# Two cross-attention layers with top-1 and top-2 routed expert feed-forward

A Trainium2 kernel in raw Bass, and a series of changes to it. Each change is traced through the code, then its result is given.

The kernel keeps 2048 tokens in `X` as 16 chunks of 128 rows and runs two layers, each a cross-attention step followed by a routed feed-forward over 8 experts. Each engine has a `Queue` whose counted instructions increment one semaphore and whose DMAs increment others, so a token is a pair of semaphore and count, and `on` adds a wait only where the queue has not already waited that far. The routers normalise rows, transpose them on the tensor engine into `PB[4]` and `PB[5]` alternately (in layer 1 through `turn`), and scatter the rows to DRAM by expert. `experts` then streams one expert's weights per 128-row tile into `WS[0]` and `WS[1]` in turn, with loads on `sp`, matmuls on `pe`, and activations and copies on `ac` and `ve`. Buffers such as `Z0`, `Z1` and `WS` are reused across phases, and the token waits, together with each queue's own order, keep those uses apart.

## The inputs

The reference program's inputs, by name, type and shape:

~~~text
x: float32 [1, 2048, 256]
ctx_2048: float32 [1, 1601, 512]
mask_BxS2_if0: int32 [1, 1601]
mask_BxS2_ik0: int32 [1, 1601]
g_xattn: float32 [2]
g_ffn: float32 [2]
L0_xattn_W_in: float32 [256, 256]
L0_xattn_b_in: float32 [256]
L0_xattn_g_res: float32 [256]
L0_xattn_g_init: float32 [512]
L0_ffn_router_w: float32 [256, 8]
L0_ffn_router_b: float32 [8]
L0_ffn_w1: float32 [8, 256, 2048]
L0_ffn_w2: float32 [8, 1024, 256]
L1_xattn_b: float32 [1]
L1_ffn_rw1: float32 [256, 1024]
L1_ffn_rb1: float32 [1024]
L1_ffn_rw2: float32 [1024, 8]
L1_ffn_rb2: float32 [8]
L1_ffn_w1: float32 [8, 256, 1024]
L1_ffn_b1: float32 [8, 1024]
L1_ffn_w2: float32 [8, 1024, 256]
L1_ffn_b2: float32 [8, 256]
~~~

## The kernel

This version passes the check below. Parts that the changes do not touch are left out, as marked.

~~~python
from contextlib import ExitStack
import numpy as np
import concourse.bass as bass
from concourse import mybir
F32 = mybir.dt.float32
F32R = mybir.dt.float32r
I32 = mybir.dt.int32
U32 = mybir.dt.uint32
BF16 = mybir.dt.bfloat16
ALU = mybir.AluOpType
ACT = mybir.ActivationFunctionType
AX = mybir.AxisListType
P = 128
D = 256
T = 2048
NC = T // P
S2 = 1601
NK = 13
REM = S2 - 12 * P
E = 8
FF = 1024
NT0 = T // P + E - 1
NT1 = 2 * T // P + E - 1
EPS = 1e-5
MASKED = -1e30
BEYOND = -3e38
C_ID, C_L, C_L2, C_U, C_ONE = 0, 128, 256, 384, 512
C_SEG, C_IO8, C_IOT, C_TP, C_SEG16 = 640, 896, 904, 944, 960
C_PAD = 1088
C_N = 1089
SMN = 2600
# ... lines 32 to 51 left out
class Queue:
    def __init__(self, sem):
        self.sem, self.n, self.ops, self.seen = sem, 0, [], {}
    def do(self, make, count=True):
        if count:
            self.n += 1
            self.ops.append(lambda e: make(e).then_inc(self.sem, 1))
            return (self.sem, self.n)
        self.ops.append(make)
        return None
    def on(self, *tokens):
        for token in tokens:
            if token is None:
                continue
            sem, n = token
            if self.seen.get(sem.name, 0) < n:
                self.seen[sem.name] = n
                self.ops.append(lambda e, sem=sem, n=n: e.wait_ge(sem, n))
    def dma(self, dsem, make):
        dsem.n += 16
        self.ops.append(lambda e: make(e).then_inc(dsem.sem, 16))
        return (dsem.sem, dsem.n)
    def play(self, e):
        for op in self.ops:
            op(e)
class DmaSem:
    def __init__(self, sem):
        self.sem, self.n = sem, 0
def build(nc, cst, x, ctx_2048, plen, kmask, g_xattn, g_ffn, W_in, b_in, g_res, g_init, rw0, rb0, w01, w02,
          att_b, rw1, rb1, rw2, rb2, w11, b11, w12, b12, out):
    es = ExitStack()
    with es:
        def sb(name, shape, dt=F32):
            return es.enter_context(nc.sbuf_tensor(name, shape, dt))[:, :]
        def queue(name):
            return Queue(es.enter_context(nc.semaphore(name)))
        def dsem(name):
            return DmaSem(es.enter_context(nc.semaphore(name)))
        sp, pe, ac, ve, po = (queue(n) for n in ("q_sp", "q_pe", "q_ac", "q_ve", "q_po"))
        X = sb("X", [P, NC * D]).rearrange("p (c d) -> p c d", d=D)
        WS = [sb(f"WS{i}", [P, 6144]) for i in range(2)]
        KS = sb("KS", [P, E * NK * P], F32R).rearrange("p (h k) -> p h k", h=E)
        V = sb("V", [P, NK * D]).rearrange("p (c d) -> p c d", d=D)
        Z0 = sb("Z0", [P, 4096])
        Z1 = sb("Z1", [P, 4096])
        QS = [sb(f"QS{i}", [P, 2048], F32R).rearrange("p (h q) -> p h q", h=4) for i in range(2)]
        AK = [sb(f"AK{i}", [P, 1024], F32R).rearrange("p (h c) -> p h c", h=8) for i in range(2)]
        AU = [sb(f"AU{i}", [P, 512], F32R).rearrange("p (h c) -> p h c", h=4) for i in range(2)]
        MBH = sb("MBH", [P, 2 * NK], F32R)
        CT = sb("CT", [P, C_N])
        SM = sb("SM", [P, SMN])
        SI = sb("SI", [P, 128], I32)
        CK = Z1[:, 0:NK * D].rearrange("p (c d) -> p c d", d=D)
        PQ = es.enter_context(nc.psum_tensor("PQ", [P, 2048], F32))[:, :]
        PB = [PQ[:, 512 * i:512 * i + 512] for i in range(4)]
        PB += [es.enter_context(nc.psum_tensor(f"PB{i}", [P, 512], F32))[:, :] for i in range(4, 8)]
        def scratch(name, rows):
            return nc.dram_tensor(name, [rows, D], F32, kind="Internal").ap()
        dep_d, xs0, ys0, xs1, ys1 = (scratch(n, r) for n, r in (
            ("dep_d", NK * P), ("xs0", NT0 * P), ("ys0", NT0 * P), ("xs1", NT1 * P), ("ys1", NT1 * P)))
        at = [0]
        def sm(n):
            at[0] += n
            assert at[0] <= SMN, at[0]
            return SM[:, at[0] - n:at[0]]
# ... lines 117 to 127 left out
        mxx, sc7 = sm(80), sm(280)
        plugi, posi, eidi, ntii, mski = SI[:, 0:16], SI[:, 16:48], SI[:, 48:88], SI[:, 88:96], SI[:, 96:109]
        d_c, d_s, d_p, d_k, d_v, d_x = (dsem(n) for n in ("d_c", "d_s", "d_p", "d_k", "d_v", "d_x"))
        Win = Z0[:, 0:512].rearrange("p (k n) -> p k n", k=2)
        gIB, bIB = Z0[:, 512:768], Z0[:, 768:1024]
        U3 = [Z0[:, 1024 + 256 * i:1280 + 256 * i] for i in range(3)]
        DR = [Z0[:, 1792 + 256 * i:2048 + 256 * i] for i in range(2)]
        junk = Z0[:, 2304:2304 + 1602]
        plrow = WS[0][0:1, 0:1601].bitcast(I32)
        plf = WS[0][0:1, 1602:3204]
        cum = WS[0][0:1, 3204:4806]
        lz = WS[0][0:1, 4806:4816]
        rowt = Z0[0:1, 2304:2304 + 1601]
        def load(q, d, dst, src):
            return q.dma(d, lambda e: e.dma_start(dst, src))
        load(sp, d_p, plrow, plen)
        for c in range(0, NC, 4):
            t_x = load(sp, d_x, X[:, c:c + 4, :], x[c * P:(c + 4) * P, :].rearrange("(c p) d -> p c d", p=P))
        t_mz = ve.do(lambda e: e.memset(CK[:, 12, :], 0.0))
        t_vz = ve.do(lambda e: e.memset(V[:, 12, :], 0.0))
        t_p = (d_p.sem, 16)
        load(ac, d_c, CT, cst)
        t_c = (d_c.sem, 16)
        load(ac, d_k, CK[:, 0:12, :], ctx_2048[0:12 * P, 0:D].rearrange("(c p) d -> p c d", p=P))
        ac.on(t_mz, t_vz)
        load(ac, d_k, CK[0:REM, 12, :], ctx_2048[12 * P:S2, 0:D])
        load(ac, d_k, V[:, 0:12, :], ctx_2048[0:12 * P, D:2 * D].rearrange("(c p) d -> p c d", p=P))
        load(ac, d_k, V[0:REM, 12, :], ctx_2048[12 * P:S2, D:2 * D])
        t_k = load(ac, d_k, mski, kmask)
        load(sp, d_s, gIB, g_init[:, 0:D].partition_broadcast(P))
        load(sp, d_s, bIB, b_in.partition_broadcast(P))
        load(sp, d_s, Win, W_in.rearrange("(k p) n -> p k n", p=P))
        load(sp, d_s, gres, g_res)
        load(sp, d_s, gates[:, 0:2], g_xattn.partition_broadcast(P))
        load(sp, d_s, gates[:, 2:4], g_ffn.partition_broadcast(P))
        load(sp, d_s, attb, att_b.partition_broadcast(P))
        load(sp, d_s, rw0s.rearrange("p (k n) -> p k n", k=2), rw0.rearrange("(k p) n -> p k n", p=P))
        load(sp, d_s, rb0s, rb0.partition_broadcast(P))
        load(sp, d_s, rb1s, rb1)
        load(sp, d_s, rw2s.rearrange("p (k n) -> p k n", k=8), rw2.rearrange("(k p) n -> p k n", p=P))
        t_s = load(sp, d_s, rb2s, rb2.partition_broadcast(P))
        zero = WS[1][:, 3072:5120]
        t_z = po.do(lambda e: e.memset(zero, 0.0))
        po.do(lambda e: e.memset(nh, -0.5))
        d_z = dsem("d_z")
        ac.on(t_z)
        for buf, nt in ((xs0, NT0), (xs1, NT1)):
            v = buf.rearrange("(p r) d -> p (r d)", p=P)
            for r in range(0, nt, 8):
                k = min(8, nt - r)
                t_zero = load(ac, d_z, v[:, r * D:(r + k) * D], zero[:, 0:k * D])
        for t in AK + AU:
# ... lines 180 to 191 left out
        def link(q, make):
            t = q.do(make)
            q.on(t)
            return t
# ... lines 196 to 218 left out
        ve.on(t_k)
        ac.on(t_k, t_mz, t_vz)
        for c in range(NK):
            ac.do(lambda e, c=c: e.activation(PB[4][:, 0:D], CK[:, c, :], ACT.Square, accum_out=ssk[:, c:c + 1]))
# ... lines 223 to 229 left out
        ve.on(t)
        link(ve, lambda e: e.tensor_scalar(rs, rs, float(np.float32(np.exp(-0.001))), None, ALU.mult))
        d_dr = [dsem(f"d_dr{i}") for i in range(2)]
        t_u, t_sc, t_dr = [], [], []
        def evac_dep(c):
            ve.on(t_sc[c])
            if c >= 2:
                ve.on(t_dr[c - 2])
            t = ve.do(lambda e: e.tensor_tensor(DR[c % 2], PB[6 + c % 2][:, 0:D], bIB, ALU.add))
            sp.on(t)
            t_dr.append(load(sp, d_dr[c % 2], dep_d[c * P:(c + 1) * P, :], DR[c % 2]))
            return t
# ... lines 242 to 259 left out
        def stats(c, after=None):
            ve.on(after)
            t = ve.do(lambda e: e.bn_stats(st6[:, 6 * c:6 * c + 6], X[:, c, :]))
            ve.on(t)
            return ve.do(lambda e: e.bn_aggr(mv[:, 2 * c:2 * c + 2], st6[:, 6 * c:6 * c + 6]))
        mean = mv.rearrange("p (c s) -> p c s", s=2)[:, :, 0]
        var = mv.rearrange("p (c s) -> p c s", s=2)[:, :, 1]
        def inv_std(after):
            ve.on(after)
            t = ve.do(lambda e: e.tensor_scalar(rst, var, EPS, None, ALU.add))
            po.on(t)
            t = po.do(lambda e: e.tensor_tensor(rst, rst, nh, ALU.pow))
            ve.on(t)
            return t
# ... lines 274 to 286 left out
        HIN = [WS[1][:, 256 * i:256 * i + 256] for i in range(4)]
        HT = [WS[1][:, 1024 + 256 * i:1280 + 256 * i] for i in range(4)]
        DG = [WS[1][:, 2048 + 256 * i:2304 + 256 * i] for i in range(4)]
# ... lines 290 to 322 left out
        def cols(v, n):
            return v.rearrange("p (c e) -> p c e", e=n)
        def route(picks, logits_at, rb, nt, after):
            cc = NC * picks
            l3, a3 = cols(lg, E), cols(la, E)
# ... lines 328 to 331 left out
            def pick(k, m):
                link(ve, lambda e: e.tensor_reduce(m, l3, AX.X, ALU.max))
                link(ve, lambda e: e.tensor_tensor(a3, l3, m.unsqueeze(2).broadcast_to([P, NC, E]), ALU.is_lt))
                link(ve, lambda e: e.scalar_tensor_tensor(a3, a3, 100.0, iota, ALU.mult, ALU.add))
                link(ve, lambda e: e.tensor_reduce(tt, a3, AX.X, ALU.min))
                link(ve, lambda e: e.tensor_tensor(oh[:, k * NC:(k + 1) * NC, :], iota,
                                                   tt.unsqueeze(2).broadcast_to([P, NC, E]), ALU.is_equal))
# ... lines 339 to 378 left out
            t_pos = link(ve, lambda e: e.tensor_copy(posi[:, 0:cc], pos[:, 0:cc]))
            b7 = sc7[:, 0:nt * 7].rearrange("p (t e) -> p t e", e=7)
            link(ve, lambda e: e.tensor_tensor(b7, CT[:, C_IOT:C_IOT + nt].unsqueeze(2).broadcast_to([P, nt, 7]),
                                               bi[:, 0:7].unsqueeze(1).broadcast_to([P, nt, 7]), ALU.is_ge))
            link(ve, lambda e: e.tensor_reduce(mxx[:, 0:nt], b7, AX.X, ALU.add))
            t_eid = link(ve, lambda e: e.tensor_copy(eidi[:, 0:nt], mxx[:, 0:nt]))
            return t_pos, t_eid
        def scatter(c, xnt, xs, t_xn, picks, dst, free):
            po.on(t_xn)
            for k in range(picks):
                j = k * NC + c
                t = po.dma(dst, lambda e, j=j: e.indirect_dma_start(
                    xs, bass.IndirectOffsetOnAxis(ap=posi[:, j:j + 1].bitcast(U32), axis=0), xnt, None))
            return t
        XN = [WS[1][:, 256 * i:256 * i + 256] for i in range(4)]
        XT = [WS[1][:, 1024 + 256 * i:1280 + 256 * i] for i in range(4)]
        inv_std(t_st[NC - 1])
        t_xn, t_tr, t_xt, t_mm = {}, {}, {}, {}
        for c in range(NC + 1):
            if c < NC:
                ve.on(t_tr.get(c - 4))
                t_xn[c] = ve.do(lambda e, c=c: e.tensor_scalar(XN[c % 4], X[:, c, :], mean[:, c:c + 1],
                                                               rst[:, c:c + 1], ALU.subtract, ALU.mult))
                pe.on(t_xn[c], t_xt.get(c - 2))
                for k in range(2):
                    t_tr[c] = pe.do(lambda e, c=c, k=k: e.transpose(PB[4 + c % 2][:, k * P:k * P + P],
                                                                    XN[c % 4][:, k * P:k * P + P], ident))
                ac.on(t_tr[c], t_mm.get(c - 4))
                t_xt[c] = ac.do(lambda e, c=c: e.activation(XT[c % 4], PB[4 + c % 2][:, 0:D], ACT.Copy))
# ... lines 408 to 414 left out
        t_pos, t_eid = route(1, PB[6][:, 0:NC * E].rearrange("p (c e) -> p c e", e=E), rb0s, NT0, t_mm[NC - 1])
        d_sc = [dsem(f"d_sc{i}") for i in range(4)]
        t_sct = {}
        po.on(t_pos, t_zero)
        for c in range(NC):
            ve.on(t_tr[NC - 1], t_sct.get(c - 4))
            t = ve.do(lambda e, c=c: e.tensor_scalar(XN[c % 4], X[:, c, :], mean[:, c:c + 1],
                                                     rst[:, c:c + 1], ALU.subtract, ALU.mult))
            t_sct[c] = scatter(c, XN[c % 4], xs0, t, 1, d_sc[c % 4], None)
        t_scat = [t_sct[c] for c in range(NC - 4, NC)]
        ve.on(t_k)
        link(ve, lambda e: e.tensor_scalar(mb[:, 0:NK], mski, -MASKED, MASKED, ALU.mult, ALU.add))
        link(ve, lambda e: e.tensor_scalar(mb[:, 0:NK], mb[:, 0:NK], attb[:, 0:1], None, ALU.add))
        link(ve, lambda e: e.tensor_tensor(mb[:, 12:13], mb[:, 12:13], CT[:, C_PAD:C_PAD + 1], ALU.add))
        link(ve, lambda e: e.tensor_copy(MBH[:, 0:NK], mb))
        t_mbh = link(ve, lambda e: e.tensor_tensor(MBH[:, NK:2 * NK], mb, MBH[:, 0:NK].bitcast(F32), ALU.subtract))
        link(ve, lambda e: e.tensor_copy(ssk, mski))
        t = link(ve, lambda e: e.tensor_reduce(flag[:, 0:1], ssk, AX.X, ALU.max))
        pe.on(t)
# ... lines 434 to 438 left out
        ve.on(t)
        t_flag = link(ve, lambda e: e.tensor_scalar(flag[:, 2:3], PB[4][:, 0:1], 32.0 ** -0.5, None, ALU.mult))
        t_kst, t_kev = {}, []
        def keys_a(c):
            a = AK[c % 2]
            k3 = CK[:, c, :].rearrange("p (h d) -> p h d", h=E)
            ve.on(t_kst.get(c - 2), t_au, t_mbh)
            t = ve.do(lambda e: e.tensor_copy(a[:, :, 0:32], k3))
            ve.do(lambda e: e.tensor_copy(a[:, :, 32:64], k3))
            for j, o in ((0, 96), (1, 98)):
                ve.do(lambda e, j=j, o=o: e.tensor_copy(
                    a[:, :, o:o + 1],
                    MBH[:, j * NK + c:j * NK + c + 1].bitcast(F32).unsqueeze(1).broadcast_to([P, E, 1])))
            ve.on(t)
            return ve.do(lambda e: e.tensor_tensor(a[:, :, 64:96], k3, a[:, :, 0:32].bitcast(F32), ALU.subtract))
        t_trf = [t_flag, t_flag]
        trn = [0]
        def turn(ins, after, evac, free=None):
            j = trn[0] % 2
            trn[0] += 1
            bank = PB[4 + j]
            pe.on(*after, t_trf[j])
            for i, v in enumerate(ins):
                t = pe.do(lambda e, i=i, v=v: e.transpose(bank[:, i * P:i * P + P], v, ident), count=i == len(ins) - 1)
            t_trf[j] = evac(bank, t)
            return t, t_trf[j]
        d_w1 = [dsem(f"d_w1{i}") for i in range(2)]
        d_w2 = [dsem(f"d_w2{i}") for i in range(2)]
        d_b = [dsem(f"d_b{i}") for i in range(2)]
        d_xl = [dsem(f"d_xl{i}") for i in range(2)]
        d_y = [dsem(f"d_y{i}") for i in range(2)]
        FXL = [Z0[:, 256 * i:256 * i + 256] for i in range(2)]
        FXT = [Z0[:, 512 + 256 * i:768 + 256 * i] for i in range(2)]
        FS = [Z0[:, 1024 + 512 * i:1536 + 512 * i] for i in range(2)]
        FHT = [Z0[:, 2048 + 512 * i:2560 + 512 * i] for i in range(2)]
        FY = [Z0[:, 3072 + 256 * i:3328 + 256 * i] for i in range(2)]
        FB = [Z0[:, 3584 + 256 * i:3840 + 256 * i] for i in range(2)]
        def experts(layer, nt, xs, ys, w_up, w_down, t_ready, extra, t_eid):
            up_n = 2 * FF if layer == 0 else FF
            t_xl, t_xt, t_xtr, t_up, t_s, t_h, t_ht, t_htr, t_dn, t_y, t_yd, t_w = ({} for _ in range(12))
            regs = {}
            sp.on(t_eid)
            def load_w(i):
                sl = i % 2
                sp.on(t_dn.get(2 * (i - 2) + 1))
                def up(e):
                    regs[i] = e.value_load(eidi[0:1, i:i + 1], min_val=0, max_val=E - 1)
                    return e.dma_start(WS[sl][:, 0:2 * up_n].rearrange("p (k n) -> p k n", k=2),
                                       w_up[bass.ds(regs[i] * D, D), :].rearrange("(k p) n -> p k n", p=P))
                def down(e):
                    return e.dma_start(WS[sl][:, 4096:6144].rearrange("p (c n) -> p c n", c=8),
                                       w_down[bass.ds(regs[i] * FF, FF), :].rearrange("(c p) n -> p c n", p=P))
                t_w[i] = [sp.dma(d_w1[sl], up), sp.dma(d_w2[sl], down)]
                if layer == 1:
                    sp.on(t_y.get(i - 2), t_ht.get(2 * (i - 2) + 1))
                    sp.dma(d_b[sl], lambda e: e.dma_start(b1c[sl], b11[bass.ds(regs[i] * P, P), :]))
                    t_w[i].append(sp.dma(d_b[sl], lambda e: e.dma_start(
                        FB[sl], b12[bass.ds(regs[i], 1), :].partition_broadcast(P))))
            def load_x(i):
                sp.on(t_xtr.get(i - 2))
                t_xl[i] = load(sp, d_xl[i % 2], FXL[i % 2], xs[i * P:(i + 1) * P, :])
            def turn_x(i):
                def evac(bank, t):
                    ac.on(t, t_up.get(2 * (i - 2) + 1))
                    return ac.do(lambda e: e.activation(FXT[i % 2], bank[:, 0:D], ACT.Copy))
                t_xtr[i], t_xt[i] = turn([FXL[i % 2][:, k * P:k * P + P] for k in range(2)], [t_xl[i]], evac)
                if i + 2 < nt:
                    load_x(i + 2)
            def up(c):
                i, n = divmod(c, 2)
                w = WS[i % 2][:, 0:2 * up_n].rearrange("p (k n) -> p k n", k=2)
                pe.on(t_xt[i], t_w[i][0], t_h.get(c - 2))
                parts = ((0, n * 512), (1, FF + n * 512)) if layer == 0 else ((0, n * 512),)
                for b, o in parts:
                    for k in range(2):
                        t = pe.do(lambda e, b=b, o=o, k=k: e.matmul(
                            PB[2 * (c % 2) + b], FXT[i % 2][:, k * P:k * P + P], w[:, k, o:o + 512],
                            start=k == 0, stop=k == 1), count=k == 1)
                t_up[c] = t
                a, g = PB[2 * (c % 2)], PB[2 * (c % 2) + 1]
                s = FS[c % 2]
                if layer == 0:
                    ac.on(t, t_htr.get(c - 2))
                    t_s[c] = ac.do(lambda e: e.activation(s, a, ACT.Silu))
                    ve.on(t_s[c])
                    t_h[c] = ve.do(lambda e: e.tensor_tensor(s, s, g, ALU.mult))
                else:
                    ve.on(t, t_htr.get(c - 2))
                    t_h[c] = ve.do(lambda e: e.tensor_copy(s, a))
            def turn_h(c):
                i, n = divmod(c, 2)
                def evac(bank, t):
                    ac.on(t, t_dn.get(c - 2))
                    if layer == 0:
                        return ac.do(lambda e: e.activation(FHT[c % 2], bank, ACT.Copy))
                    ac.on(t_w[i][2])
                    for j in range(4):
                        r = ac.do(lambda e, j=j: e.activation(FHT[c % 2][:, j * P:j * P + P], bank[:, j * P:j * P + P],
                                                              ACT.Silu, bias=b1c[i % 2][:, 4 * n + j:4 * n + j + 1]))
                    return r
                t_htr[c], t_ht[c] = turn([FS[c % 2][:, j * P:j * P + P] for j in range(4)], [t_h[c]], evac)
            def down(c):
                i, n = divmod(c, 2)
                w = WS[i % 2][:, 4096:6144].rearrange("p (c n) -> p c n", c=8)
                y = PB[6 + i % 2][:, 0:D]
                pe.on(t_ht[c], t_w[i][1], t_y.get(i - 2))
                for j in range(4):
                    t_dn[c] = pe.do(lambda e, j=j: e.matmul(y, FHT[c % 2][:, j * P:j * P + P], w[:, 4 * n + j, :],
                                                            start=n == 0 and j == 0, stop=n == 1 and j == 3),
                                    count=j == 3)
                if n == 1:
                    ve.on(t_dn[c], t_yd.get(i - 2))
                    if layer == 0:
                        t_y[i] = ve.do(lambda e: e.tensor_copy(FY[i % 2], y))
                    else:
                        ve.on(t_w[i][2])
                        t_y[i] = ve.do(lambda e: e.tensor_tensor(FY[i % 2], y, FB[i % 2], ALU.add))
                    if i + 2 < nt:
                        load_w(i + 2)
                    sp.on(t_y[i])
                    t_yd[i] = load(sp, d_y[i % 2], ys[i * P:(i + 1) * P, :], FY[i % 2])
            sp.on(*t_ready)
            for i in range(2):
                load_w(i)
                load_x(i)
            turn_x(0)
            for c in range(2 * nt + 2):
                if c < 2 * nt:
                    up(c)
                if 1 <= c <= 2 * nt:
                    turn_h(c - 1)
                if c % 2 == 0 and c // 2 + 1 < nt:
                    turn_x(c // 2 + 1)
                if c >= 2:
                    down(c - 2)
                extra(c)
            return [t_yd[nt - 2], t_yd[nt - 1]], t_dn[2 * nt - 1]
        def keys_b(c, t_a):
            for f in range(2):
                def evac(bank, t, f=f):
                    ac.on(t)
                    return ac.do(lambda e: e.activation(
                        KS[:, 4 * f:4 * f + 4, c * P:c * P + P], bank.rearrange("p (h k) -> p h k", h=4), ACT.Copy))
                t_kst[c], r = turn([AK[c % 2][:, 4 * f + h, :].bitcast(F32) for h in range(4)], [t_a], evac)
            t_kev.append(r)
        def keys(c):
            if c % 2 == 1 and 1 <= c // 2 + 1 <= NK:
                keys_b(c // 2, keys_a(c // 2))
        t_yd, t_last = experts(0, NT0, xs0, ys0, w01, w02,
                               [*t_scat, t_sct[NC - 1], t_pos, t_x1[NC - 1], t_tr[NC - 1], t_pq], keys, t_eid)
        GR = [Z1[:, 256 * i:256 * i + 256] for i in range(8)]
        d_gr = [dsem(f"d_gr{i}") for i in range(8)]
# ... lines 591 to 593 left out
        for c in range(NC):
            po.on(t_x2.get(c - 8))
            t = po.dma(d_gr[c % 8], lambda e, c=c: e.indirect_dma_start(
                GR[c % 8], None, ys0, bass.IndirectOffsetOnAxis(ap=posi[:, c:c + 1].bitcast(U32), axis=0)))
            ve.on(t)
            t_x2[c] = ve.do(lambda e, c=c: e.scalar_tensor_tensor(X[:, c, :], GR[c % 8], pr[:, c:c + 1], X[:, c, :],
# ... lines 600 to 607 left out
        QT = [Z0[:, 2048 + 128 * i:2176 + 128 * i] for i in range(2)]
        REC, OT = Z0[:, 2304:2816], Z0[:, 2816:3328]
        MP = [Z0[:, 3328 + 16 * i:3344 + 16 * i] for i in range(2)]
        MX, NM = Z0[:, 3360:3364], Z0[:, 3364:3368]
        PT = [Z1[:, 1024 * i:1024 * i + 1024] for i in range(4)]
        t_trf[0], t_trf[1] = t_trf
        PIECE = NK * P // 4
        ring = trn
# ... lines 616 to 620 left out
        def maxima(n):
            qg, hf = divmod(n, 2)
            q = QS[n % 2]
            for t4 in range(4):
# ... lines 625 to 631 left out
                t = ve.do(lambda e, c=c, qt=qt: e.tensor_scalar(
                    qt, X[:, c, hf * P:hf * P + P], mean[:, c:c + 1], rst2[:, c:c + 1], ALU.subtract, ALU.mult))
                ve.on(t)
                t = ve.do(lambda e, a=a, q3=q3: e.tensor_copy(a[:, 0:4, 0:32], q3))
# ... lines 636 to 642 left out
                t = ve.do(lambda e, a=a, q3=q3: e.tensor_tensor(a[:, 0:4, 32:64], q3, a[:, 0:4, 0:32].bitcast(F32),
                                                                ALU.subtract))
                def evac(bank, tt_, t4=t4):
                    ve.on(tt_, t_qfree.get(n - 2))
                    return ve.do(lambda e: e.tensor_copy(q[:, :, t4 * P:t4 * P + P],
                                                         bank.rearrange("p (h k) -> p h k", h=4)))
                t_aq[j], t_q = turn([a[:, h, :].bitcast(F32) for h in range(4)], [t], evac)
                yield
                mp = MP[j % 2]
# ... lines 652 to 671 left out
                def evac2(bank, tt_, t4=t4):
                    ve.on(tt_)
                    return ve.do(lambda e: e.tensor_copy(
                        q[96:128, :, t4 * P:t4 * P + P], bank[96:128, :].rearrange("p (h k) -> p h k", h=4)))
                t_aut[j], t_qs[n] = turn([au[:, h, :].bitcast(F32) for h in range(4)], [t], evac2)
                yield
        t_bank = [None, None]
# ... lines 679 to 681 left out
        def attend(n, side):
# ... lines 683 to 701 left out
            def values(kc):
                for pr_ in range(2):
                    g, t = exps[(kc, pr_)]
                    pe.on(t)
                    if kc == 0:
                        pe.on(t_at.get(n - 1), t_last, t_yd[1], (0 and None) or t_x3.get("o"))
                    for h in range(2):
                        hh = 2 * pr_ + h
                        for bank, lhs in ((6, V[:, kc, (4 * hf + hh) * 32:(4 * hf + hh) * 32 + 32]), (7, ones[:, 0:32])):
                            t_pt[g] = pe.do(lambda e, bank=bank, lhs=lhs, hh=hh, g=g, h=h: e.matmul(
                                PB[bank][32 * hh:32 * hh + 32, :], lhs, PT[g % 4][:, 512 * h:512 * h + 512],
                                start=kc == 0, stop=kc == NK - 1, tile_position=(0, 32 * hh)), count=h == 1 and bank == 7)
            for kc in range(NK + 1):
                if kc < NK:
# ... lines 716 to 728 left out
            t_at[n] = t
            def evac(bank, tt_):
                ve.on(tt_)
                v = X[:, 4 * qg:4 * qg + 4, hf * P:hf * P + P]
                return ve.do(lambda e: e.scalar_tensor_tensor(v, bank.rearrange("p (c d) -> p c d", c=4), tg[:, 1:2], v,
                                                              ALU.mult, ALU.add))
            t_x3["t"], t_x3[n] = turn([OT[:, j * P:j * P + P] for j in range(4)], [t], evac)
        pe.on(*t_yd)
        for _ in maxima(0):
            pass
        for n in range(8):
            attend(n, maxima(n + 1) if n < 7 else iter(()))
        for c in range(NC):
            t = stats(c, t_x3[7])
        inv_std(t)
        XR = [Z1[:, 256 * i:256 * i + 256] for i in range(4)]
        XG = [Z1[:, 1024 + 1024 * i:2048 + 1024 * i].rearrange("p (k q) -> p k q", k=2) for i in range(2)]
        HR = [Z1[:, 3072 + 512 * i:3584 + 512 * i] for i in range(2)]
        LT = Z0[0:8, 2048:2560]
        t_xn, t_xtr, t_xg, t_hb, t_hr, t_lm, t_rb = {}, {}, {}, {}, {}, {}, {}
        ve.on(t_pt[pairs[0] - 1])
        t_lt = None
        for g in range(4):
            for t4 in range(4):
                c = 4 * g + t4
                ve.on(t_xtr.get(c - 4))
                t_xn[c] = ve.do(lambda e, c=c: e.tensor_scalar(XR[c % 4], X[:, c, :], mean[:, c:c + 1],
                                                               rst[:, c:c + 1], ALU.subtract, ALU.mult))
                def evac(bank, t, g=g, t4=t4):
                    ve.on(t, t_rb.get(8 * (g - 2) + 7))
                    return ve.do(lambda e: e.tensor_copy(XG[g % 2][:, :, t4 * P:t4 * P + P],
                                                         bank[:, 0:D].rearrange("p (k q) -> p k q", k=2)))
                t_xtr[c], t_xg[g] = turn([XR[c % 4][:, k * P:k * P + P] for k in range(2)], [t_xn[c]], evac)
            for f in range(9):
                if f < 8:
                    m = 8 * g + f
                    pe.on(t_xg[g], t_rw, t_hr.get(m - 4), t_bank[0], t_bank[1])
                    for k in range(2):
                        t_rb[m] = pe.do(lambda e, k=k, m=m, f=f, g=g: e.matmul(
                            PB[m % 4], RW1[:, k, f * P:f * P + P], XG[g % 2][:, k, :], start=k == 0, stop=k == 1))
                    ac.on(t_rb[m], t_lm.get(m - 2))
                    t_hr[m] = ac.do(lambda e, m=m, f=f: e.activation(HR[m % 2], PB[m % 4], ACT.Silu,
                                                                     bias=rb1s[:, f:f + 1]))
                if f >= 1:
                    m = 8 * g + f - 1
                    pe.on(t_hr[m], t_lt, t_at[7])
                    t_lm[m] = pe.do(lambda e, m=m, f=f: e.matmul(PB[6][0:8, :], rw2s[:, 8 * f - 8:8 * f], HR[m % 2],
                                                                 start=f == 1, stop=f == 8))
            ve.on(t_lm[8 * g + 7], t_x3.get(("l", g - 1)), t_at[7])
            t_lt = ve.do(lambda e: e.tensor_copy(LT, PB[6][0:8, :]))
            pe.on(t_lt)
            for t4 in range(4):
                c = 4 * g + t4
                t_x3[("l", g)] = pe.do(lambda e, c=c, t4=t4: e.transpose(PB[7][:, c * E:c * E + E],
                                                                         LT[:, t4 * P:t4 * P + P], ident[0:8, 0:8]))
        pe.on(t_trf[0], t_trf[1])
        t_pos, t_eid = route(2, PB[7][:, 0:NC * E].rearrange("p (c e) -> p c e", e=E), rb2s, NT1, t_x3[("l", 3)])
        t_sct = {}
        po.on(t_pos)
        ve.on(t_xtr[NC - 1])
        for c in range(NC):
            ve.on(t_sct.get(c - 4))
            t = ve.do(lambda e, c=c: e.tensor_scalar(XR[c % 4], X[:, c, :], mean[:, c:c + 1],
                                                     rst[:, c:c + 1], ALU.subtract, ALU.mult))
            t_sct[c] = scatter(c, XR[c % 4], xs1, t, 2, d_sc[c % 4], None)
        t_scat = [t_sct[c] for c in range(NC - 4, NC)]
        t_yd, t_last = experts(1, NT1, xs1, ys1, w11, w12, [*t_scat, t_rb[31], (ac.sem, ac.n), (ve.sem, ve.n)],
                               lambda c: None, t_eid)
        po.on(*t_yd)
        t_o = {}
        d_o = dsem("d_o")
        t_free = {}
        for c in range(NC):
            g1, g2 = GR[(2 * c) % 8], GR[(2 * c + 1) % 8]
            for k, g in ((0, g1), (1, g2)):
                po.on(t_free.get(c - 4))
                t = po.dma(d_gr[(2 * c + k) % 8], lambda e, c=c, k=k, g=g: e.indirect_dma_start(
                    g, None, ys1, bass.IndirectOffsetOnAxis(ap=posi[:, k * NC + c:k * NC + c + 1].bitcast(U32), axis=0)))
                ve.on(t)
                t = ve.do(lambda e, c=c, k=k, g=g: e.scalar_tensor_tensor(X[:, c, :], g, pr[:, k * NC + c:k * NC + c + 1],
# ... lines 809 to 816 left out
        def _(e):
            sp.play(e)
        @block.tensor
        def _(e):
            pe.play(e)
        @block.scalar
        def _(e):
            ac.play(e)
        @block.vector
        def _(e):
            ve.play(e)
        @block.gpsimd
        def _(e):
            po.play(e)
def kernel(x, ctx_2048, mask_BxS2_if0, mask_BxS2_ik0, g_xattn, g_ffn, L0_xattn_W_in, L0_xattn_b_in, L0_xattn_g_res,
# ... lines 832 to 834 left out
    from concourse.bass_utils import run_bass_kernel_spmd
    def arr(a, *shape):
        return np.ascontiguousarray(np.asarray(a).reshape(shape))
    def by_partition(a, n):
        a = np.asarray(a).reshape(-1)
        r = np.zeros(n * P, a.dtype)
        r[:a.size] = a
        return np.ascontiguousarray(r.reshape(n, P).T)
    ins = {
        "cst": constants(),
        "x": arr(x, T, D),
        "ctx_2048": arr(ctx_2048, S2, 2 * D),
        "plen": arr(mask_BxS2_if0, 1, S2),
        "kmask": by_partition(mask_BxS2_ik0, NK),
        "g_xattn": arr(g_xattn, 1, 2),
        "g_ffn": arr(g_ffn, 1, 2),
        "W_in": np.ascontiguousarray(np.asarray(L0_xattn_W_in).T),
        "b_in": arr(L0_xattn_b_in, 1, D),
        "g_res": by_partition(L0_xattn_g_res, 2),
        "g_init": arr(L0_xattn_g_init, 1, 2 * D),
        "rw0": arr(L0_ffn_router_w, D, E),
        "rb0": arr(L0_ffn_router_b, 1, E),
        "w01": arr(L0_ffn_w1, E * D, 2 * FF),
        "w02": arr(L0_ffn_w2, E * FF, D),
        "att_b": arr(L1_xattn_b, 1, 1),
        "rw1": arr(L1_ffn_rw1, D, FF),
        "rb1": by_partition(L1_ffn_rb1, 8),
        "rw2": arr(L1_ffn_rw2, FF, E),
        "rb2": arr(L1_ffn_rb2, 1, E),
        "w11": arr(L1_ffn_w1, E * D, FF),
        "b11": np.ascontiguousarray(np.asarray(L1_ffn_b1).reshape(E, 8, P).transpose(0, 2, 1).reshape(E * P, 8)),
        "w12": arr(L1_ffn_w2, E * FF, D),
        "b12": arr(L1_ffn_b2, E, D),
    }
    nc = bacc.Bacc("TRN2", target_bir_lowering=False, num_devices=1)
    args, arrays = {}, {}
    for name, a in ins.items():
        arrays["in_" + name] = a
        args[name] = nc.dram_tensor("in_" + name, a.shape, mybir.dt.from_np(a.dtype), kind="ExternalInput").ap()
    out = nc.dram_tensor("out_0", (T, D), F32, kind="ExternalOutput").ap()
    build(nc, out=out, **args)
    r = run_bass_kernel_spmd(nc, [arrays], core_ids=[0])
    return np.asarray(r.results[0]["out_0"]).reshape(1, T, D)
~~~

## The check

Each version is built for the chip and then run in the instruction-level simulator with its race detector on. The run must end, and the outputs must be finite and agree with the reference within bounds. A version can fail by a data race (a PSUM bank conflict among them), a semaphore race, a deadlock, NaN or inf, wrong values, a read of memory that it has not written, or a refusal by the build. The simulator fills memory that was never written with NaN and refuses most reads of bytes that still belong to an earlier tile.

## Change 1, to the kernel above

~~~diff
--- before.py
+++ after.py
@@ -848,7 +848,7 @@
         "kmask": by_partition(mask_BxS2_ik0, NK),
         "g_xattn": arr(g_xattn, 1, 2),
         "g_ffn": arr(g_ffn, 1, 2),
-        "W_in": np.ascontiguousarray(np.asarray(L0_xattn_W_in).T),
+        "W_in": arr(L0_xattn_W_in, D, D),
         "b_in": arr(L0_xattn_b_in, 1, D),
         "g_res": by_partition(L0_xattn_g_res, 2),
         "g_init": arr(L0_xattn_g_init, 1, 2 * D),
~~~

The change passes `W_in` to the device in its given layout through `arr(L0_xattn_W_in, D, D)`, where the host previously transposed it. Two things are to be checked: whether the axis that `Win` places on partitions through `"(k p) n -> p k n"` is the axis that the reference contracts, and whether the array given for `in_W_in` has the shape, dtype and contiguity that its DRAM tensor and load expect.

The load is `load(sp, d_s, Win, W_in.rearrange("(k p) n -> p k n", p=P))`, so row `k * 128 + p` of the DRAM array goes to partition `p` and its columns run along the free axis. A matmul contracts the partition axis. In the kernel above, which passes, the array is the transpose of `L0_xattn_W_in`, so partitions carry that parameter's second axis, which is therefore the axis the reference contracts. The change leaves the load and every user of `Win` alone. Element `[p, k, n]` was `L0_xattn_W_in[n, k * 128 + p]` and is now `L0_xattn_W_in[k * 128 + p, n]`, so the first axis is contracted.

`arr(L0_xattn_W_in, D, D)` gives a contiguous 256 by 256 array and keeps the dtype, exactly as the transposed array did. The DRAM tensor takes its shape and dtype from it, and the load fits. Because the matrix is square, nothing refuses it. The two arrays agree only for a symmetric weight, which no printed line makes it, so products with `Win` use the wrong matrix and the output is wrong.

Verdict: it gives wrong values.

Result: the version gave wrong values.

~~~text
output 0 (1, 2048, 256): relative error 6.720e-01 (under 2e-2 is asked for); farthest at (0, 623, 23): -36.116024017333984 for 35.49863815307617
~~~

## Change 2, to the kernel above

~~~diff
--- before.py
+++ after.py
@@ -478,17 +478,20 @@
             t_xl, t_xt, t_xtr, t_up, t_s, t_h, t_ht, t_htr, t_dn, t_y, t_yd, t_w = ({} for _ in range(12))
             regs = {}
             sp.on(t_eid)
-            def load_w(i):
+            def load_up(i):
                 sl = i % 2
-                sp.on(t_dn.get(2 * (i - 2) + 1))
+                sp.on(t_up.get(2 * (i - 2) + 1))
                 def up(e):
                     regs[i] = e.value_load(eidi[0:1, i:i + 1], min_val=0, max_val=E - 1)
                     return e.dma_start(WS[sl][:, 0:2 * up_n].rearrange("p (k n) -> p k n", k=2),
                                        w_up[bass.ds(regs[i] * D, D), :].rearrange("(k p) n -> p k n", p=P))
-                def down(e):
-                    return e.dma_start(WS[sl][:, 4096:6144].rearrange("p (c n) -> p c n", c=8),
-                                       w_down[bass.ds(regs[i] * FF, FF), :].rearrange("(c p) n -> p c n", p=P))
-                t_w[i] = [sp.dma(d_w1[sl], up), sp.dma(d_w2[sl], down)]
+                t_w[i] = [sp.dma(d_w1[sl], up)]
+            def load_down(i):
+                sl = i % 2
+                sp.on(t_dn.get(2 * (i - 2) + 1))
+                t_w[i].append(sp.dma(d_w2[sl], lambda e: e.dma_start(
+                    WS[sl][:, 4096:6144].rearrange("p (c n) -> p c n", c=8),
+                    w_down[bass.ds(regs[i] * FF, FF), :].rearrange("(c p) n -> p c n", p=P))))
                 if layer == 1:
                     sp.on(t_y.get(i - 2), t_ht.get(2 * (i - 2) + 1))
                     sp.dma(d_b[sl], lambda e: e.dma_start(b1c[sl], b11[bass.ds(regs[i] * P, P), :]))
@@ -554,17 +557,20 @@
                         ve.on(t_w[i][2])
                         t_y[i] = ve.do(lambda e: e.tensor_tensor(FY[i % 2], y, FB[i % 2], ALU.add))
                     if i + 2 < nt:
-                        load_w(i + 2)
+                        load_down(i + 2)
                     sp.on(t_y[i])
                     t_yd[i] = load(sp, d_y[i % 2], ys[i * P:(i + 1) * P, :], FY[i % 2])
             sp.on(*t_ready)
             for i in range(2):
-                load_w(i)
                 load_x(i)
+                load_up(i)
+                load_down(i)
             turn_x(0)
             for c in range(2 * nt + 2):
                 if c < 2 * nt:
                     up(c)
+                    if c % 2 and c // 2 + 2 < nt:
+                        load_up(c // 2 + 2)
                 if 1 <= c <= 2 * nt:
                     turn_h(c - 1)
                 if c % 2 == 0 and c // 2 + 1 < nt:
~~~

The change splits `load_w` into `load_up`, gated by `t_up` and queued right after `up(c)`, and `load_down`, which keeps the `t_dn` gate. Two things are to be checked: whether `regs[i]` still holds expert `i`'s index when `load_down(i)` issues after the `value_load` of `load_up(i + 1)`, and whether each `t_up` wait in `sp` can be met without a transfer queued behind it.

`regs` is keyed by `i`, and each `up(e)` stores its own `value_load` under its key. `load_up(i + 1)` is queued at `c` = 2i - 1, and `load_down(i)` later in that iteration, when `down(2i - 3)` is traced. One other `value_load` falls between, but it assigns `regs[i + 1]`. Registers are allocated for the kernel, so two indices are live together and `regs[i]` still names expert `i`.

`load_up(i + 2)` is queued at `c` = 2i + 1 and waits on `t_up[2i + 1]`. Columns `0:2 * up_n` are read only by `up(2i)` and `up(2i + 1)`, and the Trainium skill's TensorE page says matmuls complete in program order, so those reads are over. Columns `4096:6144` keep the `t_dn` gate. To reach `up(2i + 1)`, `pe` needs `load_up(i)` from `c` = 2i - 3, `load_x(i + 1)` from 2i - 4 for `turn_x(i + 1)`, and `load_down(i - 1)` from 2i - 3 for `down(2i - 2)`. All stand ahead on `sp`, as do the bias loads and `ys` stores that `ac` and `ve` wait on for these steps, so the wait is met.

Verdict: it passes the check.

Result: the version passed the check.

## Change 3, to the kernel above

~~~diff
--- before.py
+++ after.py
@@ -788,9 +788,9 @@
         ve.on(t_xtr[NC - 1])
         for c in range(NC):
             ve.on(t_sct.get(c - 4))
-            t = ve.do(lambda e, c=c: e.tensor_scalar(XR[c % 4], X[:, c, :], mean[:, c:c + 1],
+            t = ve.do(lambda e, c=c: e.tensor_scalar(XN[c % 4], X[:, c, :], mean[:, c:c + 1],
                                                      rst[:, c:c + 1], ALU.subtract, ALU.mult))
-            t_sct[c] = scatter(c, XR[c % 4], xs1, t, 2, d_sc[c % 4], None)
+            t_sct[c] = scatter(c, XN[c % 4], xs1, t, 2, d_sc[c % 4], None)
         t_scat = [t_sct[c] for c in range(NC - 4, NC)]
         t_yd, t_last = experts(1, NT1, xs1, ys1, w11, w12, [*t_scat, t_rb[31], (ac.sem, ac.n), (ve.sem, ve.n)],
                                lambda c: None, t_eid)
@@ -848,7 +848,7 @@
         "kmask": by_partition(mask_BxS2_ik0, NK),
         "g_xattn": arr(g_xattn, 1, 2),
         "g_ffn": arr(g_ffn, 1, 2),
-        "W_in": np.ascontiguousarray(np.asarray(L0_xattn_W_in).T),
+        "W_in": arr(L0_xattn_W_in, D, D),
         "b_in": arr(L0_xattn_b_in, 1, D),
         "g_res": by_partition(L0_xattn_g_res, 2),
         "g_init": arr(L0_xattn_g_init, 1, 2 * D),
~~~

The change builds the layer-1 scatter rows in `XN` where they were built in `XR`, and passes `W_in` to the device without the host transpose. Two things are to be checked: whether every earlier access to `WS[1][:, 0:1024]` is ordered before the scatter loop writes `XN`, and whether the axis that `Win` places on partitions is the one that the reference contracts.

`XN` is `WS[1][:, 0:1024]`. Layer 0 last filled it with up-weights through `WS[sl][:, 0:2 * up_n]`, tile 21 being the last odd tile of `NT0` = 23, and `pe` waits on `t_w[i][0]` before reading them. Ahead of the scatter loop, `ve.on(t_lm[8 * g + 7], ...)` at `g` = 3 waits on `t_lm[31]`. That token follows every layer-0 matmul and `t_rb[31]`, the last read of `RW1`, and matmuls complete in program order. `ve.on(t_sct.get(c - 4))` guards each reuse, and `t_scat` in `t_ready` holds back layer 1's weight loads. The scatter's use of `XN` is ordered.

`Win` takes row `k * 128 + p` of the DRAM array onto partition `p`, and a matmul contracts partitions. The kernel above passes with the transposed parameter, so the reference contracts the second axis of `L0_xattn_W_in`. `arr(L0_xattn_W_in, D, D)` puts the first axis there instead. Both arrays are 256 by 256, so the build and the load accept it, and every product with `Win` uses the transposed matrix. The output is wrong.

Verdict: it gives wrong values.

Result: the version gave wrong values.

~~~text
output 0 (1, 2048, 256): relative error 6.720e-01 (under 2e-2 is asked for); farthest at (0, 623, 23): -36.116024017333984 for 35.498634338378906
~~~

## Change 4, to the kernel above

~~~diff
--- before.py
+++ after.py
@@ -451,7 +451,7 @@
                     MBH[:, j * NK + c:j * NK + c + 1].bitcast(F32).unsqueeze(1).broadcast_to([P, E, 1])))
             ve.on(t)
             return ve.do(lambda e: e.tensor_tensor(a[:, :, 64:96], k3, a[:, :, 0:32].bitcast(F32), ALU.subtract))
-        t_trf = [t_flag, t_flag]
+        t_trf = [None, None]
         trn = [0]
         def turn(ins, after, evac, free=None):
             j = trn[0] % 2
~~~

The change starts `t_trf` as two `None` entries, so the first `turn` on each of `PB[4]` and `PB[5]` no longer waits on `t_flag`. Two things are to be checked: whether the vector read of `PB[4][:, 0:1]` for `flag[:, 2:3]` is ordered before the first transpose into `PB[4]`, and whether every earlier reader of `PB[5]` is ordered before the first transpose into it.

`t_flag` is the token of the vector `tensor_scalar` that reads `PB[4][:, 0:1]`. The first `turn` is `turn_x(0)` in `experts(0, ...)`, with `trn[0]` at 0, so its bank is `PB[4]`, and `pe.on(*after, t_trf[j])` now waits on `t_xl[0]` alone. That load follows `sp.on(t_eid)` and `sp.on(*t_ready)`, whose tokens were all made before the `t_flag` line, so none counts that read. Every earlier wait on `pe` also predates it. The transpose can write `PB[4][:, 0:128]` while the vector engine reads column 0 on the same 128 partitions. The Trainium skill's PSUM page says two engines on one bank and quadrant collide without arbitration. The transpose can also overwrite the value meant for `flag[:, 2:3]` before it is read.

`turn` first uses `PB[5]` in `turn_x(1)`, after `up(0)`. Vector reads up to the reduce into `flag[:, 0:1]` are covered by the `pe.on(t)` after it. `up(0)` waits on the experts' `t_xt[0]`, a ScalarE token later than all router copies into `XT`. `PB[5]` is ordered; the race is on `PB[4]`.

Verdict: it fails with a data race.

Result: the version failed with a data race.

~~~text
PsumBankConflict: PSUM bank conflict (core 0): PE WRITE(PB4) and the earlier DVE READ(PB4) both use PSUM bank 4, partitions 0-31, and nothing orders them: the earlier instruction is DVE instruction #246 and engine PE is only synchronized with DVE instructions through #245. Two engines may not access one 2048-byte PSUM bank within the same 32-partition quadrant at the same time, reads included and whether or not their bytes overlap (here partitions 0-127 on DVE and 0-127 on PE): the bank is one single-ported RAM per partition and the hardware does not arbitrate. On trn2 the NEFF runs to completion and NRT reports TRAINIUM_NC_ERROR_TYPE_PSUM_COLLISION (NRT_EXEC_COMPLETED_WITH_ERR, code 1004), a colliding read can return corrupted data and a colliding Activation or DVE write is mostly dropped; measured for every pairing of a PE write, an Activation read or write and a DVE read or write in one block, clean across quadrants and across banks. Order the two with a semaphore wait, or put them on different banks. (neuron-cc's scheduler fences such pairs, in a pass concourse does not run; Tile serializes the accesses to each PSUM bank.)
[cut]
~~~

## Change 5, to the kernel above

~~~diff
--- before.py
+++ after.py
@@ -752,7 +752,7 @@
             for t4 in range(4):
                 c = 4 * g + t4
                 ve.on(t_xtr.get(c - 4))
-                t_xn[c] = ve.do(lambda e, c=c: e.tensor_scalar(XR[c % 4], X[:, c, :], mean[:, c:c + 1],
+                t_xn[c] = ve.do(lambda e, c=c: e.tensor_scalar(XN[c % 4], X[:, c, :], mean[:, c:c + 1],
                                                                rst[:, c:c + 1], ALU.subtract, ALU.mult))
                 def evac(bank, t, g=g, t4=t4):
                     ve.on(t, t_rb.get(8 * (g - 2) + 7))
~~~

The change makes the layer-1 router's `tensor_scalar` write its normalised rows to `XN[c % 4]`, while the transposes in `turn` still read `XR[c % 4]`. Two things are to be checked: whether `XR[c % 4]` holds chunk `c`'s normalised rows when `turn` reads it, and whether writing `WS[1][:, 0:1024]` leaves intact any data that `RW1` or other readers still need.

The router's `tensor_scalar` now writes `XN[c % 4]`, while `turn([XR[c % 4][:, k * P:k * P + P] for k in range(2)], [t_xn[c]], evac)` still transposes `XR[c % 4]`. The wait on `t_xn[c]` is met by a write elsewhere. `XR` is `Z1[:, 0:1024]`, the same columns as `PT[0]`, which `values` streamed as attention weights. No line of the router loop writes `XR`; the scatter loop does so only after `route(2, ...)`. The transposes therefore read attention leftovers, and chunks `c`, `c + 4`, `c + 8` and `c + 12` share one panel, so `XG` and `LT` are not computed from the normalised rows.

`WS[1][:, 0:1024]` last held, among printed writes, layer 0's up-weights for tile 21, whose matmuls are long past in the `pe` queue. Its next printed use is layer 1's weight load, held back by `t_ready`. No printed reader loses data there; the placement of `RW1` is not printed, and the first place decides without it. `route` picks experts and weights from logits not computed from the rows, so the layer-1 feed-forward gives wrong values.

Verdict: it gives wrong values.

Result: the version gave wrong values.

~~~text
output 0 (1, 2048, 256): relative error 4.300e-01 (under 2e-2 is asked for); farthest at (0, 217, 199): -0.48618531227111816 for -33.77589416503906
~~~

## Change 6, to the kernel above

~~~diff
--- before.py
+++ after.py
@@ -145,11 +145,12 @@
             t_x = load(sp, d_x, X[:, c:c + 4, :], x[c * P:(c + 4) * P, :].rearrange("(c p) d -> p c d", p=P))
         t_mz = ve.do(lambda e: e.memset(CK[:, 12, :], 0.0))
         t_vz = ve.do(lambda e: e.memset(V[:, 12, :], 0.0))
+        t_iz = ve.do(lambda e: e.memset(mski, 0))
         t_p = (d_p.sem, 16)
         load(ac, d_c, CT, cst)
         t_c = (d_c.sem, 16)
         load(ac, d_k, CK[:, 0:12, :], ctx_2048[0:12 * P, 0:D].rearrange("(c p) d -> p c d", p=P))
-        ac.on(t_mz, t_vz)
+        ac.on(t_iz)
         load(ac, d_k, CK[0:REM, 12, :], ctx_2048[12 * P:S2, 0:D])
         load(ac, d_k, V[:, 0:12, :], ctx_2048[0:12 * P, D:2 * D].rearrange("(c p) d -> p c d", p=P))
         load(ac, d_k, V[0:REM, 12, :], ctx_2048[12 * P:S2, D:2 * D])
~~~

The change adds a vector memset of `mski`, and has the `ac` queue wait on its token `t_iz` in place of `t_mz` and `t_vz` before the remaining context loads. Two things are to be checked: whether the wait on `t_iz` also covers the memsets of `CK[:, 12, :]` and `V[:, 12, :]`, and whether the `kmask` DMA into `mski` is ordered after its memset.

`t_mz`, `t_vz` and `t_iz` come from the first three printed `ve.do` calls, and each adds 1 to `q_ve`, so, with none earlier in the lines left out, their counts are 1, 2 and 3. `ac.on(t_iz)` makes the `ac` queue wait for 3. The Trainium skill's PSUM page states that the VectorE queue is strict FIFO, so a count of 3 means that the memsets of `CK[:, 12, :]` and `V[:, 12, :]` have also finished. Their loads, `CK[0:REM, 12, :]` and `V[0:REM, 12, :]`, are queued after that wait. The one context load ahead of it writes `CK[:, 0:12, :]`, which none of the three memsets touches.

`t_k = load(ac, d_k, mski, kmask)` stands after the same wait on the same queue. A DMA's semaphore wait is held by the issuing sequencer before dispatch, so the transfer starts only when the memset of `mski` is done. It rewrites all 13 columns on 128 partitions. `t_k` is 80 on `d_k`, five loads of 16, and `ve.on(t_k)` precedes the reads of `mski`, so they see the `kmask` values.

Verdict: it passes the check.

Result: the version passed the check.

## Change 7, to the kernel above

~~~diff
--- before.py
+++ after.py
@@ -145,6 +145,7 @@
             t_x = load(sp, d_x, X[:, c:c + 4, :], x[c * P:(c + 4) * P, :].rearrange("(c p) d -> p c d", p=P))
         t_mz = ve.do(lambda e: e.memset(CK[:, 12, :], 0.0))
         t_vz = ve.do(lambda e: e.memset(V[:, 12, :], 0.0))
+        t_iz = ve.do(lambda e: e.memset(mski, 0))
         t_p = (d_p.sem, 16)
         load(ac, d_c, CT, cst)
         t_c = (d_c.sem, 16)
~~~

The change adds a vector memset of `mski` after the memsets of `CK[:, 12, :]` and `V[:, 12, :]`, and leaves every wait as it was. Two things are to be checked: whether the `kmask` DMA into `mski` on the `ac` queue is ordered after `t_iz`, and whether the later vector reads of `mski`, which follow `t_k`, see the `kmask` values.

`mski` is `SI[:, 96:109]`, 13 columns. The new memset is the third printed `ve.do`, so, with none earlier in the lines left out, `t_iz` is count 3 on `q_ve`, after 1 for `t_mz` and 2 for `t_vz`. On the `ac` queue the only printed wait ahead of `t_k = load(ac, d_k, mski, kmask)` is `ac.on(t_mz, t_vz)`, which stops at count 2. The loads queued between it and the `kmask` load are issued without waiting on the vector engine. With `q_ve` at 2, the sequencer may dispatch the `kmask` DMA while the third memset has not finished. Both write the same 13 columns on all 128 partitions, and no semaphore orders them: that is a race between two writes.

`t_k` is 80 on `d_k`, five loads of 16, and `ve.on(t_k)` stands before the reads of `mski`. That wait shows that the DMA has landed, and the memset is earlier on the same vector queue, but neither fixes which write came last. If the memset lands second, `mski` is 0 for every key and `mb` starts from `MASKED` throughout.

Verdict: it fails with a data race.

Result: the version failed with a data race.

~~~text
RaceCondition: Single-core race (core 0)
WRITE(SI) without proper synchronization with prior op WRITE(SI) which is DVE instruction #3, but this WRITE is only synchronized with DVE instructions through #2. The current op is SDMA packets on HWDGE queue of Activation (qActDynamicHW) engines 0,1,2,3,4,5,6,7,8,9,10,11,12,13,14,15 (#5 on engine 0).
Prior Instruction I-9050 : DVE Memset out=[dt.int32@SI_set+96:[[128, 128], [1, 13]]] mode=Const constant=0  update:S[q_ve]++1
Current Instruction I-7656 : ACT DMACopy out=[dt.int32@SI_set+96:[[128, 128], [1, 13]]] in=[dt.int32@in_kmask_set:[[13, 128], [1, 13]]] queue=qActDynamicHW mode=Copy oob_is_err=True cce_op=AluOpType.bypass single_packet=False ant_dge_precooked=True  update:S[d_k]+=16
~~~
